# A change to a kernel

A Trainium2 kernel in raw Bass. Each change is traced through the code before it is run; then its result is given, and at the end why.

## The inputs

From the reference program:

~~~python
kernel_name = 'mk_sandwich_d2_jaxref_r4_fe0d1c'
~~~

The reference program's inputs, by name, type and shape:

~~~text
L0_attn_X: float32 [8, 512, 256]
L0_attn_Wq: float32 [512, 256]
L0_attn_Wk: float32 [512, 256]
L0_attn_Wv: float32 [512, 256]
L0_attn_Wo: float32 [256, 512]
L0_attn_lq1: float32 [16, 16]
L0_attn_lk1: float32 [16, 16]
L0_attn_lq2: float32 [16, 16]
L0_attn_lk2: float32 [16, 16]
L0_attn_rms_scale: float32 [32]
L0_ffn_wqkv: float32 [2, 256, 1536]
L0_ffn_q_scale: float32 [2, 64]
L0_ffn_k_scale: float32 [2, 64]
L0_ffn_wo: float32 [2, 512, 256]
L0_ffn_ln_g: float32 [2, 256]
L0_ffn_ln_b: float32 [2, 256]
L0_ffn_w1: float32 [2, 256, 1364]
L0_ffn_b1: float32 [2, 1364]
L0_ffn_w2: float32 [2, 682, 256]
L0_ffn_b2: float32 [2, 256]
L1_attn_Wqk_t: float32 [256, 256]
L1_attn_Wv_t: float32 [256, 256]
L1_attn_Wo_t: float32 [256, 256]
L1_attn_tau_t: float32 [16, 1, 1]
L1_attn_Wqk_c: float32 [256, 256]
L1_attn_Wv_c: float32 [256, 256]
L1_attn_Wo_c: float32 [256, 256]
L1_attn_tau_c: float32 [8, 1, 1]
L1_attn_ln1_w: float32 [256]
L1_attn_ln1_b: float32 [256]
L1_attn_ln2_w: float32 [256]
L1_attn_ln2_b: float32 [256]
L1_attn_gamma1: float32 [256]
L1_attn_gamma2: float32 [256]
L1_ffn_gate_w: float32 [256, 8]
L1_ffn_w1: float32 [8, 256, 512]
L1_ffn_b1: float32 [8, 512]
L1_ffn_ln1_g: float32 [8, 512]
L1_ffn_ln1_b: float32 [8, 512]
L1_ffn_w2: float32 [8, 512, 256]
L1_ffn_b2: float32 [8, 256]
L1_ffn_ln_g: float32 [256]
L1_ffn_ln_b: float32 [256]
~~~

## The kernel

This version passes the check below. Parts that the changes do not touch are left out, as marked.

~~~python
import concourse.bass as bass
from concourse import mybir
from contextlib import ExitStack
fp32 = mybir.dt.float32
fp32r = mybir.dt.float32r
bf16 = mybir.dt.bfloat16
ALU = mybir.AluOpType
ACT = mybir.ActivationFunctionType
AX = mybir.AxisListType
B, N, D = 8, 512, 256
P = 128
NT = N // P
KD = D // P
EPS = 1e-5
class Stage:
    def __init__(self, nc, name, side):
# ... lines 17 to 23 stand in the diff
        return Signal(self.ctx, self.nc, self.name + name, per_batch)
    def close(self):
        self.ctx.close()
        self.nc.clear_and_free_semaphores(self.ctx.semaphores)
# ... lines 28 to 30 left out
        self.sem = nc.alloc_semaphore(name=name)
        ctx.semaphores.append(self.sem)
        self.per_batch = per_batch
    def at(self, b, k):
        b, ahead = b if isinstance(b, tuple) else (b, 0)
        return b * self.per_batch + (ahead * self.per_batch + k)
def standing_wait(eng, sem, value, passed):
    eng.wait_ge(sem, value)
    eng.sem_inc(passed, 1)
class Order:
    def __init__(self, eng, steps, b):
        self.eng, self.steps, self.b, self.n = eng, steps, b, 0
    def __call__(self, ins, standing=None):
        self.n += 1
        ins.then_inc(self.steps.sem, 1)
        self.eng.wait_ge(self.steps.sem, self.steps.at(self.b, self.n))
        if standing is not None:
            self.eng.sem_inc(standing, 1)
# ... lines 49 to 52 left out
        last = nc.vector.bn_stats(stats[:, t, :], src)
    link(last, standing=passed)
    for t in range(len(srcs)):
        last = nc.vector.bn_aggr(mv[:, t, :], stats[:, t, :])
    return last
class InverseRoots:
# ... lines 59 to 70 left out
    def wait(self, eng, b, k):
        eng.wait_ge(self.ready.sem, self.ready.at(b, k + 1))
def normalise(nc, dst, src, mv, rstd, t):
    return nc.vector.tensor_scalar(dst, src, mv[:, t, 0:1], rstd[:, t:t + 1], ALU.subtract, ALU.mult)
def column(vec, p=P):
    return vec.rearrange("(n p) -> p n", p=p)
def differential_attention(nc, side, ident, x_dram, out_dram, normed_dram, wq, wk, wv, wo, lam_vecs, rms_scale, con):
    H, DH, M = 16, 16, 2
    D2 = M * DH * H
    HV = M * DH
    G = D2 // P
    J = 2
    HJ = H // J
    HG = H // G
    TILES = J * 2 * M
    K_ALL = 4 * DH
    SLOTS = 8
# ... lines 88 to 112 left out
    sb, signal, ctx = own.sb, own.flag, own.ctx
    def run(following):
        x_in = sb("x_in", [P, NT, D])
        x_res = sb("x_res", [P, NT, D])
# ... lines 117 to 119 left out
        halves = sb("halves", [P, 4, J, M, N], fp32r)
        packed_qk = sb("packed_qk", [P, 2, SLOTS, M, N], fp32r)
        v = sb("v", [P, NT, H, 2 * HV])
        probs_c0 = sb("probs_c0", [P, 2, M, N])
        probs_c13 = sb("probs_c13", [P, M, 6 * P])
# ... lines 125 to 128 left out
        oT = sb("oT", [P, G, N])
        wq_sb, wk_sb = sb("wq", [P, KD, M, H, DH]), sb("wk", [P, KD, M, H, DH])
        wv_sb = sb("wv", [P, KD, D2])
        wo_sb = sb("wo", [P, G, D])
# ... lines 133 to 139 left out
        maxima_of = sb("maxima", [P, 2, 2, M, NT])
        max_half = sb("max_half", [2 * M * NT, 2, 2, P], fp32r)
        inv = sb("inv", [P, NT, M])
# ... lines 143 to 145 left out
        o_group = [o[:, :, j * P:(j + 1) * P].rearrange("p t (h d) -> p t h d", d=HV) for j in range(G)]
# ... lines 147 to 161 left out
        x_loaded, res_loaded = signal("x_loaded", 16), signal("res_loaded", 16)
# ... lines 163 to 181 left out
        half_made, filled = signal("half_made"), signal("filled")
# ... lines 183 to 192 left out
        def batches(eng, before, body, drain):
# ... lines 194 to 210 left out
        def _(sp):
# ... lines 212 to 218 left out
            sp.dma_start(x_res[:, :, :], x_v[0]).then_inc(res_loaded.sem, 16)
            def pack(b, hd):
                slot, j, r = hd % SLOTS, hd // HJ, DH * (hd % HJ)
                for n, pair in enumerate((slice(0, 3, 2), slice(0, 4, 3), slice(1, 3, 1), slice(1, 4, 2))):
                    sp.dma_start(packed_qk[DH * n:DH * (n + 1), :, slot, :, :].bitcast(fp32),
                                 halves[r:r + DH, pair, j, :, :].bitcast(fp32)).then_inc(packed[slot].sem, 16)
# ... lines 225 to 235 left out
            def store(b):
                sp.wait_ge(y_ready.sem, y_ready.at(b, 1))
                sp.dma_start(out_v[b], x_res[:, :, :]).then_inc(stored.sem, 16)
# ... lines 239 to 242 left out
            def body(b, live):
# ... lines 244 to 256 left out
                if -1 in live:
                    store_normed(b - 1)
                    sp.dma_start(x_res[:, :, :], x_v[b]).then_inc(res_loaded.sem, 16)
# ... lines 260 to 269 left out
        def _(pool):
# ... lines 271 to 295 left out
            def add_residual(b):
                standing_wait(pool, res_loaded.sem, res_loaded.at(b, 16), passed_pool.sem)
                standing_wait(pool, y_normed.sem, y_normed.at(b, 1), passed_pool.sem)
                nc.gpsimd.tensor_tensor(x_res[:, :, :], x_res[:, :, :], y[:, :, :], ALU.add).then_inc(y_ready.sem, 1)
# ... lines 300 to 324 left out
            def before():
# ... lines 326 to 328 left out
                nc.gpsimd.memset(packed_qk[K_ALL:K_ALL + 32, 1, :, :, :].bitcast(fp32), 1.0).then_inc(filled.sem, 1)
                pool.wait_ge(filled.sem, 1)
                nc.gpsimd.memset(v[:, :, :, :], 0.0).then_inc(filled.sem, 1)
                pool.wait_ge(filled.sem, 2)
                nc.gpsimd.memset(v[:, :, :, HV:HV + 1], 1.0).then_inc(filled.sem, 1)
                pool.wait_ge(filled.sem, 3)
                nc.gpsimd.memset(mask[:, 0:(NT - 1) * P], 0.0).then_inc(filled.sem, 1)
                pool.wait_ge(filled.sem, 4)
            batches(pool, before, body, lambda b: body(b, (-1,)))
        @block.tensor
        def _(pe):
# ... lines 340 to 388 left out
            def project_out(b, t):
                if t == 0:
                    pe.wait_ge(oT_ready.sem, oT_ready.at(b, G))
# ... lines 392 to 475 left out
            def before():
# ... lines 477 to 480 left out
                pe.wait_ge(filled.sem, 4)
# ... lines 482 to 487 left out
        def _(act):
# ... lines 489 to 535 left out
            def maximum_high(b, p, live):
# ... lines 537 to 542 left out
                nc.scalar.copy(max_half[:, p % 2, 0, :], bank("m", p)[0:2 * M * NT, 0:P]).then_inc(max_high.sem, 1)
# ... lines 544 to 574 left out
            def before():
# ... lines 576 to 579 left out
                act.wait_ge(filled.sem, 4)
# ... lines 581 to 585 left out
        def _(dve):
# ... lines 587 to 596 left out
            def split_low(b, n):
                dve.wait_ge(highs.sem, highs.at(b, n + 1))
                w, j = 2 * (n // 2 % 2), n // 4
                nc.vector.tensor_tensor(halves[:, w + 1, j, n % 2, :], bank("q", n)[:, :],
                                        halves[:, w, j, n % 2, :].bitcast(fp32), ALU.subtract).then_inc(lows.sem, 1)
# ... lines 602 to 614 left out
            def maximum_low(b, p):
                dve.wait_ge(max_high.sem, max_high.at(b, p + 1))
                nc.vector.tensor_tensor(max_half[:, p % 2, 1, :], bank("m", p)[0:2 * M * NT, 0:P],
                                        max_half[:, p % 2, 0, :].bitcast(fp32), ALU.subtract).then_inc(max_low.sem, 1)
# ... lines 619 to 669 left out
            def add_last(b):
                dve.wait_ge(res_loaded.sem, res_loaded.at(b, 16))
                dve.wait_ge(y_normed.sem, y_normed.at(b, 1))
                nc.vector.tensor_tensor(x_res[:, :, :], x_res[:, :, :], y[:, :, :], ALU.add).then_inc(y_ready.sem, 1)
# ... lines 674 to 720 left out
            def set_up():
# ... lines 722 to 728 left out
                nc.vector.tensor_reduce(lam_s[:, :, :], lam_pr.rearrange("p n (h d) -> p n h d", d=DH),
                                        AX.X, ALU.add).then_inc(setup_order.sem, 1)
# ... lines 731 to 739 left out
            def before():
# ... lines 741 to 750 left out
                dve.wait_ge(filled.sem, 4)
# ... lines 752 to 758 left out
def window_attention(nc, side, ident, x_dram, out_dram, layer, w, con):
    H, DH = 8, 64
# ... lines 761 to 783 left out
    sb, signal, ctx = own.sb, own.flag, own.ctx
# ... lines 785 to 800 left out
    def ahead_sync(sp):
        sp.dma_start(x_in[:, :, :], x_v[0]).then_inc(x_loaded.sem, 16)
        for dst, src in first:
            sp.dma_start(dst, src).then_inc(first_in.sem, 16)
    def run(following):
        x_res = sb("x_res", [P, NT, D])
# ... lines 807 to 829 left out
        tables_in, weights_in, made, made_pool = signal("tables_in"), signal("weights_in"), signal("made"), signal("made_pool")
        res_loaded, stored = signal("res_loaded", 16), signal("stored", 16)
# ... lines 832 to 849 left out
        def batches(eng, before, body, drain):
# ... lines 851 to 858 left out
        def _(sp):
# ... lines 860 to 863 left out
            sp.dma_start(x_res[:, :, :], x_v[0]).then_inc(res_loaded.sem, 16)
# ... lines 865 to 876 left out
            def body(b, live, more):
                move_v(b, live)
                if -1 in live:
                    store(b)
                    sp.dma_start(x_res[:, :, :], x_v[b]).then_inc(res_loaded.sem, 16)
# ... lines 882 to 897 left out
        def _(pool):
            nc.gpsimd.memset(hT[:, 1, 0:1], 0.0)
            nc.gpsimd.memset(neg_half[:, :], -0.5).then_inc(made_pool.sem, 1)
            pool.wait_ge(made_pool.sem, 1)
            def normalise_heads(b, n):
# ... lines 903 to 908 left out
                heads = rope[:, n, :].rearrange("p (h d) -> p h d", d=DH)
# ... lines 910 to 933 left out
        def _(pe):
# ... lines 935 to 1065 left out
            def bank_free_before(kind, n):
                earlier = [use for use in order[:order.index((kind, n))] if AT[use] % 2 == AT[kind, n] % 2]
                if earlier:
# ... lines 1069 to 1072 left out
                    else:
                        free = {"h": hT_ready, "q": qk_read, "v": v_ready}[last]
                        pe.wait_ge(free.sem, k + 1)
# ... lines 1076 to 1083 left out
        def _(act):
            act.wait_ge(made_pool.sem, 1)
# ... lines 1086 to 1169 left out
        def _(dve):
# ... lines 1171 to 1203 left out
            def add_residual(after, half):
                b = ref(after, -1)
                dve.wait_ge(y_psum.sem, y_psum.at(b, half + 1))
                if half == 0:
                    dve.wait_ge(res_loaded.sem, res_loaded.at(b, 16))
# ... lines 1209 to 1221 left out
            def maxima(b, s):
                dve.wait_ge(scores_ready.sem, scores_ready.at(b, s + 1))
                nc.vector.tensor_reduce(neg_max[:, s % SETS, :], ps_s[s % 2][:, :, :].rearrange("p r (t n) -> p (r t) n", n=W),
                                        AX.X, ALU.max, negate=True).then_inc(max_ready.sem, 1)
# ... lines 1226 to 1247 left out
            def drain(b):
                step(b, 0, (-1,))
                following.ahead_vector(dve)
# ... lines 1251 to 1254 left out
    own.ahead_sync, own.run = ahead_sync, run
    return own
def gated_ffn(nc, side, ident, y_dram, x_dram, out_dram, layer, w, con, cleared=None):
    HID = 682
# ... lines 1259 to 1262 left out
    LAST = layer == 1
    own = Stage(nc, f"f{layer}_", side)
    sb, signal, ctx = own.sb, own.flag, own.ctx
    shifted = sb("shifted", [P, NT, D])
    y_res = sb("y_res", [P, NT, D])
    x_res = sb("x_res", [P, NT, D])
# ... lines 1269 to 1281 left out
    weights_in, made_pool = signal("weights_in"), signal("made_pool")
# ... lines 1283 to 1298 left out
    part = lambda c: min(P, HID - c * P)
    loads = []
    for lo, n, at in ((0, 0, 0), (HID, 1, G_AT)):
# ... lines 1302 to 1318 left out
    def ahead_sync(sp):
        load(sp, 0)
        with nc.allow_non_contiguous_dma(reason="a few small vectors, once"):
            for dst, src in loads:
                sp.dma_start(dst, src).then_inc(weights_in.sem, 16)
        sp.dma_start(y_res[:, :, :], y_v[0]).then_inc(y_res_in.sem, 16)
        if LAST:
            sp.dma_start(x_res[:, :, :], x_v[0]).then_inc(x_res_in.sem, 16)
    def ahead_gpsimd(pool):
# ... lines 1328 to 1331 left out
        nc.gpsimd.memset(neg_half[:, :], -0.5).then_inc(made_pool.sem, 1)
        pool.wait_ge(made_pool.sem, 1)
# ... lines 1334 to 1343 left out
    def ahead_vector(dve):
        dve.wait_ge(made_pool.sem, 1)
        take_stats(dve, 0)
        norm_input(dve, 0)
    def run(following):
# ... lines 1349 to 1354 left out
        def _(sp):
# ... lines 1356 to 1368 left out
            for b in range(B):
                if b == 1:
                    sp.wait_ge(arrived.sem, 16)
                if b + 1 < B:
# ... lines 1373 to 1378 stand in the diff
                if b + 1 < B:
                    sp.wait_ge(y_taken.sem, y_taken.at(b, 1))
                    if not LAST:
                        store(b)
# ... lines 1383 to 1389 stand in the diff
        @block.gpsimd
        def _(pool):
            def norm_output(b):
                roots.step(pool, b, 0, rstd_y[:, :], mv_y[:, :, 1], EPS, neg_half[:, :])
# ... lines 1394 to 1396 left out
                for t in range(NT):
                    last = nc.gpsimd.tensor_scalar(out_sb[:, t, :], yn[:, t, :], mv_y[:, t, 0:1], rstd_y[:, t:t + 1],
                                                   ALU.subtract, ALU.mult)
                last.then_inc(normed.sem, 1)
                pool.wait_ge(normed.sem, normed.at(b, 1))
                pool.wait_ge(x_res_in.sem, x_res_in.at(b, 16))
                nc.gpsimd.tensor_tensor(out_sb[:, :, :], out_sb[:, :, :], x_res[:, :, :], ALU.add).then_inc(y_ready.sem, 1)
            for b in range(B):
                if LAST and b >= 1:
# ... lines 1406 to 1416 stand in the diff
            if LAST:
                roots.step(pool, B - 1, 0, rstd_y[:, :], mv_y[:, :, 1], EPS, neg_half[:, :])
        @block.tensor
        def _(pe):
# ... lines 1421 to 1445 left out
            for b in range(B):
# ... lines 1447 to 1453 left out
                for c in range(CK):
                    m = part(c)
# ... lines 1456 to 1490 left out
        def _(dve):
# ... lines 1492 to 1495 left out
            def multiply(b, c):
                m = part(c)
# ... lines 1498 to 1503 left out
            def add_output(b):
                dve.wait_ge(y_psum.sem, y_psum.at(b, 1))
                dve.wait_ge(biased.sem, biased.at(b, 1))
                if LAST:
# ... lines 1508 to 1518 left out
            for b in range(B):
                for c in range(CK):
                    multiply(b, c)
                    if c == 0 and LAST and b >= 1:
# ... lines 1523 to 1526 left out
                        norm_input(dve, b + 1)
                    if c == 4:
                        dve.wait_ge(y_res_in.sem, y_res_in.at(b, 16))
# ... lines 1530 to 1536 stand in the diff
                roots.wait(dve, b, 0)
                out = following.handed
                for t in range(NT):
# ... lines 1540 to 1543 left out
                nc.vector.tensor_tensor(out[:, :, :], out[:, :, :], x_res[:, :, :], ALU.add).then_inc(y_ready.sem, 1)
            if LAST:
# ... lines 1546 to 1548 left out
    own.ahead_sync, own.ahead_vector, own.ahead_gpsimd, own.run = ahead_sync, ahead_vector, ahead_gpsimd, run
    return own
def diffusion_attention(nc, side, ident, x_dram, out_dram, w, con):
    H, DH = 16, 16
    CH, CDH = 8, 32
    ROWS = 32
    HG = P // ROWS
    G = H // HG
    GS = HG * NT
    STEPS = H * NT
    CHUNKS = STEPS // HG
    LAG = 22
    K_ALL = 4 * DH + 4
    C = float(DH) ** -0.5
# ... lines 1563 to 1574 stand in the diff
             38: [("g", 1, -1)], 39: [("q", 1, 1)], 40: [("c", 0, -1)], 42: [("c", 1, -1), ("t", 0, 0)],
             43: [("free", 18, Y), ("free", 19, Y), ("free", 20, Y), ("R", 2, Y)], 44: [("r", 0, -1)],
# ... lines 1577 to 1603 stand in the diff
        RING_USES.append(("s", s, 0))
        for use in EXTRA.get(s, ()):
            (HELD_USES if use[0] in "qnr" else RING_USES).append(use)
    RING_USES += [("free", 0, 0)] * (-len(RING_USES) % RING)
# ... lines 1608 to 1613 left out
    sb, signal, ctx = own.sb, own.flag, own.ctx
# ... lines 1615 to 1619 left out
    packed_qk, v = sb("packed_qk", [P, 2, H, N], fp32r), sb("v", [P, NT, H, ROWS])
    wqk_in, wqk = sb("wqk_in", [P, KD, H, DH]), sb("wqk", [P, KD, H, 2, DH])
    ln = sb("ln", [P, 4, KD])
    q_scale = sb("q_scale", [P, G])
    tau_n, n_sign, n_take = sb("tau_n", [16, 2]), sb("n_sign", [16, 2]), sb("n_take", [16, 2])
    rows, ones = sb("rows", [P, 4]), sb("ones", [P, P])
# ... lines 1626 to 1630 left out
    gamma = sb("gamma", [P, 2, D])
    tau_c = sb("tau_c", [P, KD])
    block_mask = sb("block_mask", [P, P])
    first_in, rest_in, made, made_pool = signal("first_in"), signal("rest_in"), signal("made"), signal("made_pool")
# ... lines 1635 to 1640 stand in the diff
    for n, name in enumerate(("ln1_w", "ln1_b", "ln2_w", "ln2_b")):
        first.append((ln[:, n, :], column(w[name])))
    per_group = w["tau_t"].rearrange("(j r) a c -> r (j a c)", r=HG)
    for r in range(HG):
        first.append((q_scale[ROWS * r:ROWS * r + ROWS, :], per_group[r].partition_broadcast(ROWS)))
# ... lines 1646 to 1661 left out
    def ahead_sync(sp):
        sp.dma_start(x_in[:, :, :], x_v[0]).then_inc(x_loaded.sem, 16)
        with nc.allow_non_contiguous_dma(reason="a few small vectors, once"):
            for dst, src in first:
                sp.dma_start(dst, src).then_inc(first_in.sem, 16)
            for dst, src in rest:
                sp.dma_start(dst, src).then_inc(rest_in.sem, 16)
# ... lines 1669 to 1681 left out
    def norm_input(pool, b, prior):
        standing_wait(pool, in_order.sem, in_order.at(b, 5), passed_pool.sem)
        if prior:
            standing_wait(pool, hT_psum.sem, hT_psum.at(ref(b, -1), KD), passed_pool.sem)
        for t in range(NT):
# ... lines 1687 to 1699 stand in the diff
        norm_in(pool, 0)
        norm_input(pool, 0, False)
    def input_stats(dve, b, t, prior):
        if t == 0:
            dve.wait_ge(x_loaded.sem, x_loaded.at(b, 16))
        last = nc.vector.bn_stats(stats_in[:, t, :], x_in[:, t, :])
# ... lines 1706 to 1713 left out
    def ahead_vector(dve):
        dve.wait_ge(made_pool.sem, 3)
# ... lines 1716 to 1721 left out
        nc.vector.tensor_copy(wqk[:, :, :, :, :].rearrange("p k h m d -> p (k h) m d"),
                              wqk_in[:, :, :, :].rearrange("p k h d -> p (k h) d").unsqueeze(2)
                              .to_broadcast([P, KD * H, 2, DH])).then_inc(made.sem, 1)
        dve.wait_ge(made.sem, 2)
    def run(following):
        x_res = sb("x_res", [P, NT, D])
# ... lines 1728 to 1739 left out
        mean_kept, rstd_kept = sb("mean_kept", [P, NT]), sb("rstd_kept", [P, NT])
# ... lines 1741 to 1756 left out
        res_loaded, stored = signal("res_loaded", 16), signal("stored", 16)
        h_made, hT_ready = signal("h_made"), signal("hT_ready", KD)
        q_psum, q_high, keys_high, q_split = signal("q_psum", G), signal("q_high", G), signal("keys_high", G), signal("q_split", G)
        squared = signal("squared", G)
        n_psum, n_high, n_split = signal("n_psum", 2), signal("n_high", 2), signal("n_split", 2)
        packed = [signal(f"packed{hd}", 32) for hd in range(H)]
        n_packed = [signal(f"n_packed{j}", 32) for j in range(G)]
        max_packed = [signal(f"max_packed{j}", 16) for j in range(G)]
        v_psum, v_ready = signal("v_psum", G // 2), signal("v_ready", G // 2)
        scores_ready, max_ready = signal("scores_ready", STEPS), signal("max_ready", STEPS)
        max_doubled, max_psum, max_high, max_split = signal("max_doubled", G), signal("max_psum", G), signal("max_high", G), signal("max_split", G)
        scoresT_ready, exp_done, pv_done = signal("scoresT_ready", STEPS), signal("exp_done", STEPS), signal("pv_done", CHUNKS)
        sumsT_ready, sums_psum, inverted, o_ready = (signal("sumsT_ready", G), signal("sums_psum", G),
                                                     signal("inverted", G), signal("o_ready", G))
# ... lines 1771 to 1782 left out
        def batches(eng, before, body, drain):
            before()
            body(0, (0, 1))
            with eng.Fori(1, B - 1) as b:
                body(b, (-1, 0, 1))
            body(B - 1, (-1, 0, X))
# ... lines 1789 to 1793 left out
        def _(sp):
            def pack(b, j, prior):
# ... lines 1796 to 1798 left out
                for r in range(HG):
                    hd, at = HG * j + r, ROWS * r
                    for n, pair in enumerate((slice(0, 3, 2), slice(1, 3, 1))):
                        sp.dma_start(packed_qk[ROWS * n:ROWS * (n + 1), :, hd, :].bitcast(fp32),
                                     halves[at:at + ROWS, pair, j % 2, :].bitcast(fp32)).then_inc(packed[hd].sem, 16)
            def pack_norms(b, j):
                sp.wait_ge(n_split.sem, n_split.at(b, j // 2 + 1))
                at = 8 * (j % 2)
                for side in range(2):
                    row = 2 * ROWS + 2 * side
                    sp.dma_start(packed_qk[row:row + 2, side, HG * j:HG * (j + 1), :].bitcast(fp32),
                                 norms[at:at + 8, :].bitcast(fp32)).then_inc(n_packed[j].sem, 16)
            def store(b):
                standing_wait(sp, y_ready.sem, y_ready.at(b, 1), passed.sem)
                sp.dma_start(out_v[b], x_res[:, :, :]).then_inc(stored.sem, 16)
                standing_wait(sp, stored.sem, stored.at(b, 16), passed.sem)
            def load_residual(b):
                sp.dma_start(x_res[:, :, :], x_v[b]).then_inc(res_loaded.sem, 16)
# ... lines 1817 to 1833 left out
            sp.wait_ge(made_pool.sem, 1)
# ... lines 1835 to 1839 left out
            body(0, (0, 1), True)
            with sp.Fori(1, B - 2) as b:
                body(b, (-1, 0, 1), True)
            body(B - 2, (-1, 0, 1), False)
# ... lines 1844 to 1854 stand in the diff
            load_residual(B - 1)
            following.early_landed(sp)
        @block.gpsimd
        def _(pool):
            pool.wait_ge(arrived.sem, 16)
            def make_h(b):
                standing_wait(pool, res_loaded.sem, res_loaded.at(b, 16), passed_pool.sem)
                for t in range(NT):
                    last = nc.gpsimd.tensor_scalar(h[:, t, :], x_res[:, t, :], mean_kept[:, t:t + 1], rstd_kept[:, t:t + 1],
                                                   ALU.subtract, ALU.mult)
                last.then_inc(h_made.sem, 1)
            def keep(b, prior):
                if prior:
                    standing_wait(pool, h_made.sem, h_made.at(ref(b, -1), 1), passed_pool.sem)
                nc.gpsimd.tensor_copy(mean_kept[:, :], mv_in[:, :, 0])
                nc.gpsimd.tensor_copy(rstd_kept[:, :], rstd_in[:, :]).then_inc(kept.sem, 1)
                standing_wait(pool, kept.sem, kept.at(b, 1), passed_pool.sem)
            def root_between(b):
                roots.step(pool, b, 0, rstd[:, :], mv[:, :, 1], EPS, neg_half[:, :])
                standing_wait(pool, roots.ready.sem, roots.ready.at(b, 1), passed_pool.sem)
            def norm_output(b):
                roots.step(pool, b, 1, rstd[:, :], mv[:, :, 1], EPS, neg_half[:, :])
                standing_wait(pool, roots.ready.sem, roots.ready.at(b, 2), passed_pool.sem)
                for t in range(NT):
                    last = nc.gpsimd.tensor_scalar(y[:, t, :], h[:, t, :], mv[:, t, 0:1], rstd[:, t:t + 1],
                                                   ALU.subtract, ALU.mult)
                last.then_inc(y_normed.sem, 1)
                standing_wait(pool, y_normed.sem, y_normed.at(b, 1), passed_pool.sem)
                nc.gpsimd.tensor_tensor(x_res[:, :, :], x_res[:, :, :], y[:, :, :], ALU.add).then_inc(y_ready.sem, 1)
            def body(b, live):
                if -1 in live:
                    make_h(ref(b, -1))
# ... lines 1887 to 1891 left out
                if -1 in live:
                    root_between(ref(b, -1))
                    norm_output(ref(b, -1))
            def turn_last(b):
# ... lines 1896 to 1913 stand in the diff
            batches(pool, lambda: None, lambda b, live: turn_last(b) if X in live else body(b, live), drain)
        @block.tensor
        def _(pe):
            pe.wait_ge(first_in.sem, 16 * len(first))
            pe.wait_ge(made.sem, 2)
            def bank_free(b, kind, n, live):
                uses, apart = (HELD_USES, 1) if kind in "qnr" else (RING_USES, RING)
                at = AT[kind, n] - apart
                while True:
                    last, k, d = uses[at % len(uses)]
                    d += at // len(uses)
                    if d in live and last != "free":
# ... lines 1926 to 1960 left out
                elif last == "G":
                    pe.wait_ge(following.early_read.sem, following.early_read.at(k, 1))
                elif last == "R":
# ... lines 1964 to 1979 left out
            def turn_outputs(b, k):
                pe.wait_ge(o_ready.sem, o_ready.at(b, G // KD * (k + 1)))
# ... lines 1982 to 2005 left out
            def scores(b, s):
# ... lines 2007 to 2011 left out
                nc.tensor.matmul(bank("s", s)[:, :], packed_qk[0:K_ALL, 0, hd, i * P:(i + 1) * P],
                                 packed_qk[0:K_ALL, 1, hd, :], start=True, stop=True).then_inc(scores_ready.sem, 1)
            def scores_again(b, u, prior):
# ... lines 2015 to 2022 left out
                nc.tensor.matmul(ps_again[u % 2][:, :], packed_qk[0:K_ALL + 2, 1, hd, c * P:(c + 1) * P],
                                 packed_qk[0:K_ALL + 2, 0, hd, :], start=True, stop=True).then_inc(scoresT_ready.sem, 1)
            def weigh(b, q, prior):
                g, c = q // NT, q % NT
                pe.wait_ge(exp_done.sem, exp_done.at(b, HG * (q + 1)))
                if c == 0:
# ... lines 2029 to 2031 left out
                    elif prior:
                        pe.wait_ge(sumsT_ready.sem, sumsT_ready.at(ref(b, -1), G))
                for r in range(HG):
                    last = nc.tensor.matmul(ps_o[ROWS * r:ROWS * (r + 1), :], v[:, c, HG * g + r, :], probsT[:, q % 2, r, :],
# ... lines 2036 to 2132 left out
        def _(act):
            act.wait_ge(first_in.sem, 16 * len(first))
            act.wait_ge(made.sem, 2)
            act.wait_ge(made_pool.sem, 3)
# ... lines 2137 to 2163 left out
            def evacuate_v(b, f, prior):
# ... lines 2165 to 2167 left out
                heads = 2 * HG
                nc.scalar.copy(v[:, :, heads * f:heads * (f + 1), 0:DH],
                               bank("v", f)[:, :].rearrange("p (t h d) -> p t h d", t=NT, d=DH)).then_inc(v_ready.sem, 1)
# ... lines 2171 to 2179 left out
            def copy_sums(b, g, prior):
# ... lines 2181 to 2183 left out
                elif prior:
                    act.wait_ge(sums_psum.sem, sums_psum.at(ref(b, -1), G))
# ... lines 2186 to 2266 left out
        def _(dve):
# ... lines 2268 to 2274 left out
            def split_q(b, j):
                dve.wait_ge(q_high.sem, q_high.at(b, j + 1))
                dve.wait_ge(keys_high.sem, keys_high.at(b, j + 1))
                nc.vector.scalar_tensor_tensor(halves[:, 1, j % 2, :], bank("q", j)[:, :], q_scale[:, j:j + 1],
                                               halves[:, 0, j % 2, :].bitcast(fp32), ALU.mult, ALU.subtract)
                nc.vector.scalar_tensor_tensor(halves[:, 2, j % 2, :], bank("q", j)[:, :], rows[:, 1:2],
                                               keys_half[:, :].bitcast(fp32), ALU.mult, ALU.subtract)\
                  .then_inc(q_split.sem, 1)
            def split_norms(b, half, prior):
# ... lines 2284 to 2291 left out
                nc.vector.scalar_tensor_tensor(norms[:, :], bank("n", half)[0:16, :], n_take[:, half:half + 1],
                                               norms_half[:, :].bitcast(fp32), ALU.mult, ALU.subtract)\
                  .then_inc(n_split.sem, 1)
            def maxima(b, s, prior):
                g = s // GS
                dve.wait_ge(scores_ready.sem, scores_ready.at(b, s + 1))
                if s % GS == 0:
                    if g >= 2:
                        dve.wait_ge(max_psum.sem, max_psum.at(b, g - 1))
                    elif prior:
                        dve.wait_ge(max_psum.sem, max_psum.at(ref(b, -1), G + g - 1))
                nc.vector.tensor_reduce(neg_max[:, g % 2, 0, s % GS:s % GS + 1], bank("s", s)[:, :], AX.X,
# ... lines 2304 to 2307 left out
            def split_maxima(b, g, prior):
# ... lines 2309 to 2311 left out
                elif prior:
                    dve.wait_ge(max_packed[G - 1].sem, max_packed[G - 1].at(ref(b, -1), 16))
                nc.vector.scalar_tensor_tensor(maxima_split[:, :], bank("m", g)[0:2 * GS, 0:P], rows[0:2 * GS, 1:2],
                                               max_half[:, :].bitcast(fp32), ALU.mult, ALU.subtract)\
                  .then_inc(max_split.sem, 1)
            def combine(b, g):
# ... lines 2318 to 2320 left out
                heads = bank("t", g)[:, :].rearrange("p (t r d) -> p t r d", t=NT, d=ROWS)
                nc.vector.reciprocal(inv[:, :, :], heads[:, :, :, DH]).then_inc(inverted.sem, 1)
                dve.wait_ge(inverted.sem, inverted.at(b, g + 1))
                nc.vector.tensor_tensor(o[:, :, g * HG * DH:(g + 1) * HG * DH].rearrange("p t (r d) -> p t r d", d=DH),
                                        heads[:, :, :, 0:DH], inv[:, :, :].unsqueeze(3).to_broadcast([P, NT, HG, DH]),
                                        ALU.mult).then_inc(o_ready.sem, 1)
            def add_outputs(b, half, kind, psum, added):
                dve.wait_ge(psum.sem, psum.at(b, half + 1))
                if kind == "y" and half == 0:
                    dve.wait_ge(h_made.sem, h_made.at(b, 1))
# ... lines 2331 to 2359 left out
            def channel_logits(b):
# ... lines 2361 to 2370 left out
                nc.vector.tensor_reduce(cmax[:, :], logits[:, :, :], AX.X, ALU.max, negate=True)\
# ... lines 2372 to 2378 left out
            def extras(b, uses, live):
                for kind, n, d in uses:
# ... lines 2381 to 2403 left out
                    elif kind == "T":
# ... lines 2405 to 2409 left out
                        elif n == (2, 0):
                            dve.wait_ge(n_psum.sem, n_psum.at(b, 0))
                        following.early_norm(dve, n[0], n[1])
                    elif kind == "S":
# ... lines 2414 to 2419 stand in the diff
                        following.ahead_norm(dve)
                    elif kind == "q":
                        split_q(at, n)
# ... lines 2423 to 2426 left out
            def step(b, s, live):
                extras(b, BEFORE_MAX.get(s, ()), live)
                if 0 in live:
                    maxima(b, s, -1 in live)
                extras(b, AFTER_MAX.get(s, ()), live)
            def before():
                for s in range(STEPS):
                    extras(-1, [use for use in AFTER_MAX.get(s, ()) if use[0] != "i"], (1,))
                scale_weights()
# ... lines 2436 to 2441 stand in the diff
                    last = normalise(nc, y[:, t, :], h[:, t, :], mv, rstd, t)
                last.then_inc(y_normed.sem, 1)
                dve.wait_ge(y_normed.sem, y_normed.at(b, 1))
                nc.vector.tensor_tensor(following.handed[:, :, :], x_res[:, :, :], y[:, :, :], ALU.add).then_inc(y_ready.sem, 1)
            def drain(b):
                for s in range(STEPS):
                    step(b, s, (-1, Y))
# ... lines 2449 to 2451 left out
    own.ahead_sync, own.ahead_vector, own.ahead_gpsimd, own.run = ahead_sync, ahead_vector, ahead_gpsimd, run
    own.ahead_fill = ahead_fill
    return own
def expert_mixture(nc, side, ident, x_dram, out_dram, sorted_dram, mixed_dram, w, con):
    E, H = 8, 512
    KH = H // P
    TILES = B * NT
    ROWS = B * N
    BLOCKS = 2 * TILES + E - 1
    SPARE = E * ROWS
# ... lines 2462 to 2464 left out
    sb, signal, ctx = own.sb, own.flag, own.ctx
# ... lines 2466 to 2473 left out
    ones, before_me = sb("ones", [P, P]), sb("before_me", [P, P])
# ... lines 2475 to 2487 left out
    gates_in, made_pool = signal("gates_in"), signal("made_pool")
# ... lines 2489 to 2501 left out
    gates = [(gate_w[:, :, :], w["gate_w"].rearrange("(k p) e -> p k e", p=P)),
             (ones[:, :], con["all_ones"]), (before_me[:, :], con["before_me"]), (iota[:, :], con["iota"]),
             (regions[:, :], con["regions"]), (block_starts[:, :], con["block_starts"]),
             (numbers[:, :], con["block_numbers"]), (goals[:, :], con["goals"]), (up_to[:, :, :], con["up_to"])]
    def ahead_sync(sp):
        for dst, src in gates:
            sp.dma_start(dst, src).then_inc(gates_in.sem, 16)
    def ahead_load(sp):
        sp.dma_start(x[EARLY][:, :, :], x_v[EARLY]).then_inc(x_loaded.sem, 16)
    def ahead_fill(pool):
        nc.gpsimd.memset(counts[:, 0, :], 0.0)
        nc.gpsimd.memset(neg_half[:, :], -0.5).then_inc(made_pool.sem, 1)
        pool.wait_ge(made_pool.sem, 1)
# ... lines 2515 to 2545 left out
        last = nc.vector.bn_stats(early_stats[:, t, :], lent_x[c % 2][:, t, :])
# ... lines 2547 to 2552 left out
    def early_root(pool, c):
        early_roots.step(pool, c, 0, early_rstd[:, c, :], early_mv[:, c, :, 1], EPS, neg_half[:, :])
    def early_norm(dve, c, half):
        if half == 0:
            if c == 0:
                dve.wait_ge(gates_in.sem, 16 * len(gates))
                dve.wait_ge(made_pool.sem, 1)
# ... lines 2560 to 2642 left out
    def early_scatter(pool, c, first, last):
        if first == 0:
            pool.wait_ge(early_placed.sem, early_placed.at(c, 1))
        for n in range(first, last):
            nc.gpsimd.indirect_dma_start(sorted_dram[:, :], bass.IndirectOffsetOnAxis(ap=place[:, c, n:n + 1], axis=0),
                                         lent_h[c][:, n % NT, :], None).then_inc(early_sorted.sem, 16)
    def early_landed(sp):
        sp.wait_ge(early_sorted.sem, early_sorted.at(EARLY, 0))
    def run(following):
# ... lines 2652 to 3008 left out
        def _(dve):
# ... lines 3010 to 3112 left out
            def normalise_hidden(j):
# ... lines 3114 to 3116 left out
                nc.vector.tensor_scalar(zn[:, j % 2, :], z[:, j % 2, :], mv[:, j % 2, 0:1], rstd[:, j % 2, :],
                                        ALU.subtract, ALU.mult).then_inc(zn_ready.sem, 1)
# ... lines 3119 to 3183 left out
    own.ahead_sync, own.ahead_load, own.ahead_fill, own.ahead_root, own.run = ahead_sync, ahead_load, ahead_fill, ahead_root, run
    own.ahead_stats, own.ahead_norm = (lambda dve: input_stats(dve, EARLY)), (lambda dve: norm_input(dve, EARLY))
    own.lend, own.early_load, own.early_statistics, own.early_root, own.early_norm = (lend, early_load, early_statistics,
                                                                                      early_root, early_norm)
    own.early_turn, own.early_copy, own.early_weigh, own.early_select = early_turn, early_copy, early_weigh, early_select
    own.early_exponential, own.early_rank, own.early_places = early_exponential, early_rank, early_places
    own.early_scatter, own.early_landed = early_scatter, early_landed
    own.early_copied, own.early_read, own.early_rank_read = early_copied, early_read, early_rank_read
    return own
def build(nc, a, con, out):
# ... lines 3194 to 3198 left out
    rows = nc.dram_tensor("rows_dram", (8 * B * N + P, D + 2), fp32).ap()
# ... lines 3200 to 3212 left out
        following = stages[0]("left")
# ... lines 3214 to 3230 left out
    before, own = np.where(k < q, low, 0.0), np.where(k > q, low, 0.0)
# ... lines 3232 to 3283 left out
~~~

## The check

Each version is built for the chip and then run in the instruction-level simulator with its race detector on. The run must end, and the outputs must be finite and agree with the reference within bounds. A version can fail by a data race, a semaphore race, a deadlock, NaN or inf, wrong values, a read of memory that it has not written, or a refusal by the build. The simulator fills memory that was never written with NaN and refuses most reads of bytes that still belong to an earlier tile.

## Change 1, to the kernel above

~~~diff
--- before.py
+++ after.py
@@ -17,7 +17,7 @@
         self.nc, self.name, self.side = nc, name, side
         self.ctx = ExitStack()
         self.ctx.semaphores = []
-        self.ahead_sync = self.ahead_vector = self.ahead_gpsimd = self.ahead_fill = lambda eng: None
+        self.ahead_sync = self.ahead_vector = self.ahead_gpsimd = self.ahead_fill = lambda eng, part=0: None
     def sb(self, name, shape, dt=fp32):
         return self.ctx.enter_context(self.nc.sbuf_tensor(self.name + name, shape, dt, side=self.side))
     def flag(self, name, per_batch=1):
@@ -1373,6 +1373,8 @@
                     sp.wait_ge(hn_ready.sem, hn_ready.at(b, 1))
                     load(sp, b + 1)
                 clear(b)
+                if b == B - 3:
+                    following.ahead_sync(sp)
                 if LAST and b >= 1:
                     store(b - 1)
                     sp.dma_start(x_res[:, :, :], x_v[b]).then_inc(x_res_in.sem, 16)
@@ -1383,7 +1385,6 @@
                     sp.dma_start(y_res[:, :, :], y_v[b + 1]).then_inc(y_res_in.sem, 16)
             if cleared is not None:
                 sp.dma_start(cleared[B * B * N:, :], zeros[:, 0:D + 2]).then_inc(zeros_out.sem, 16)
-            following.ahead_sync(sp)
             store(B - 1)
             if cleared is not None:
                 sp.wait_ge(zeros_out.sem, 16 * (B + 1))
@@ -1406,11 +1407,11 @@
                     norm_output(b - 1)
                 if b + 1 < B:
                     roots_in.step(pool, b + 1, 0, rstd[:, :], mv[:, :, 1], EPS, neg_half[:, :])
-                if b + 3 == B:
-                    if LAST:
+                if b < B - 2:
+                    if LAST and b >= 1:
                         pool.wait_ge(y_ready.sem, y_ready.at(b - 1, 1))
                     pool.wait_ge(roots_in.ready.sem, roots_in.ready.at(b + 1, 1))
-                    following.ahead_fill(pool)
+                    following.ahead_fill(pool, b)
             if LAST:
                 pool.wait_ge(y_ready.sem, y_ready.at(B - 2, 1))
             following.ahead_gpsimd(pool)
@@ -1530,7 +1531,7 @@
                         nc.vector.tensor_tensor(y_res[:, :, :], y_res[:, :, :],
                                                 b2[:, :].unsqueeze(1).to_broadcast([P, NT, D]), ALU.add)\
                           .then_inc(biased.sem, 1)
-                    if c == 2 and b + 1 == B:
+                    if c == 2 and b + 2 == B:
                         following.ahead_vector(dve)
                 add_output(b)
             def norm_last(b):
@@ -1563,12 +1564,12 @@
     CC = float(N) ** -0.5
     X, Y = -100, -200
     EXTRA = {0: [("m", 3, -1), ("H", (0, 0), Y), ("H", (0, 1), Y), ("free", 1, Y), ("free", 2, Y)], 2: [("q", 2, 0)],
-             4: [("free", 3, Y), ("G", 0, Y), ("free", 4, Y), ("free", 5, Y)], 7: [("q", 3, 0)],
-             8: [("H", (1, 0), Y), ("H", (1, 1), Y), ("free", 6, Y), ("free", 7, Y)], 10: [("t", 2, -1)],
-             12: [("n", 1, 0)], 13: [("o", 0, -1)], 14: [("R", 0, Y), ("G", 1, Y), ("free", 8, Y), ("free", 9, Y)],
-             16: [("m", 0, 0)], 23: [("free", 10, Y), ("R", 1, Y), ("free", 11, Y), ("free", 12, Y)],
-             26: [("v", 1, 0), ("t", 3, -1)], 27: [("o", 1, -1)], 28: [("h", 0, 1)], 29: [("y", 0, -1)],
-             30: [("y", 1, -1)],
+             4: [("free", 3, Y), ("G", 0, Y), ("free", 4, Y), ("free", 5, Y)],
+             7: [("q", 3, 0), ("H", (1, 0), Y), ("H", (1, 1), Y), ("free", 6, Y), ("free", 7, Y)],
+             10: [("t", 2, -1)], 12: [("n", 1, 0), ("G", 1, Y), ("R", 0, Y), ("free", 8, Y), ("free", 9, Y)],
+             13: [("o", 0, -1)], 16: [("m", 0, 0)],
+             22: [("free", 10, Y), ("R", 1, Y), ("free", 11, Y), ("free", 12, Y)], 26: [("v", 1, 0), ("t", 3, -1)],
+             27: [("o", 1, -1)], 28: [("h", 0, 1)], 29: [("y", 0, -1)], 30: [("y", 1, -1)],
              31: [("free", 13, Y), ("H", (2, 0), Y), ("free", 14, Y), ("H", (2, 1), Y), ("h", 1, 1)],
              32: [("m", 1, 0)], 33: [("q", 0, 1)],
              34: [("free", 15, Y), ("free", 16, Y), ("G", 2, Y), ("free", 17, Y)], 37: [("g", 0, -1)],
@@ -1577,27 +1578,27 @@
              45: [("w", 0, -1)], 46: [("d", 0, -1)], 47: [("w", 1, -1)], 48: [("m", 2, 0)], 50: [("n", 0, 1)],
              51: [("x", 0, -1)], 53: [("z", 0, -1)], 54: [("z", 1, -1)], 58: [("t", 1, 0)], 60: [("v", 0, 1)]}
     AFTER_EXP = {1: [("m", 3, -1), ("H", (0, 0), Y), ("H", (0, 1), Y)], 3: [("q", 2, 0)], 4: [("k", 2, 0)],
-                 8: [("s", 2, -1), ("q", 3, 0)], 9: [("k", 3, 0), ("H", (1, 0), Y), ("H", (1, 1), Y)],
-                 11: [("P", 0, Y)], 13: [("n", 1, 0)], 14: [("o", 0, -1)], 17: [("m", 0, 0)], 20: [("P", 1, Y)],
+                 8: [("s", 2, -1), ("q", 3, 0), ("H", (1, 0), Y), ("H", (1, 1), Y)], 9: [("k", 3, 0)],
+                 10: [("P", 0, Y)], 13: [("n", 1, 0)], 14: [("o", 0, -1)], 17: [("m", 0, 0)], 19: [("P", 1, Y)],
                  24: [("s", 3, -1)], 27: [("v", 1, 0)], 28: [("o", 1, -1)], 29: [("h", 0, 1)],
                  31: [("H", (2, 0), Y), ("H", (2, 1), Y)], 32: [("h", 1, 1)], 33: [("m", 1, 0)], 34: [("q", 0, 1)],
                  35: [("k", 0, 1)], 38: [("g", 0, -1)], 39: [("g", 1, -1), ("P", 2, Y)], 40: [("s", 0, 0)],
                  41: [("c", 0, -1), ("q", 1, 1)], 42: [("k", 1, 1)], 43: [("c", 1, -1)], 46: [("w", 0, -1)],
                  48: [("w", 1, -1), ("e", 0, -1)], 49: [("m", 2, 0)], 51: [("n", 0, 1)], 52: [("x", 0, -1)],
                  56: [("s", 1, 0)], 61: [("v", 0, 1)]}
-    BEFORE_MAX = {0: [("T", (1, 0), Y), ("T", (1, 1), Y), ("T", (1, 2), Y), ("T", (1, 3), Y)], 2: [("m", 3, -1)],
-                  11: [("t", 2, -1)], 18: [("m", 0, 0)], 27: [("t", 3, -1)], 30: [("y", 0, -1)], 31: [("y", 1, -1)],
-                  34: [("m", 1, 0)], 43: [("t", 0, 0)], 45: [("r", 0, -1)], 47: [("l", 0, -1)],
+    BEFORE_MAX = {2: [("m", 3, -1)], 11: [("t", 2, -1)], 18: [("m", 0, 0)], 27: [("t", 3, -1)], 30: [("y", 0, -1)],
+                  31: [("y", 1, -1)], 34: [("m", 1, 0)], 43: [("t", 0, 0)], 45: [("r", 0, -1)], 47: [("l", 0, -1)],
                   50: [("m", 2, 0), ("f", 0, -1)], 54: [("z", 0, -1)], 55: [("z", 1, -1)], 59: [("t", 1, 0)]}
-    AFTER_MAX = {2: [("N", (1, 0), Y), ("N", (1, 1), Y)], 5: [("q", 2, 0), ("S", 0, Y)], 10: [("q", 3, 0)],
-                 11: [("L", 0, Y)], 14: [("n", 1, 0), ("S", 1, Y)], 15: [("i", 0, 1)], 16: [("i", 1, 1)],
-                 17: [("i", 2, 1)],
-                 18: [("i", 3, 1), ("T", (2, 0), Y), ("T", (2, 1), Y), ("T", (2, 2), Y), ("T", (2, 3), Y)],
-                 20: [("T", (0, 0), X)], 21: [("T", (0, 1), X)], 22: [("T", (0, 2), X)], 23: [("T", (0, 3), X)],
-                 27: [("L", 1, Y), ("N", (2, 0), Y), ("N", (2, 1), Y)], 31: [("a", 0, -1)],
-                 32: [("a", 1, -1), ("U", 0, Y)], 34: [("g", 0, -1)], 35: [("S", 2, Y), ("V", 0, Y)],
-                 36: [("q", 0, 1)], 38: [("N", (0, 0), X)], 40: [("N", (0, 1), X)], 43: [("q", 1, 1), ("L", 2, Y)],
-                 52: [("n", 0, 1)], 55: [("b", 0, -1)], 56: [("b", 1, -1)]}
+    AFTER_MAX = {5: [("q", 2, 0), ("S", 0, Y)], 10: [("q", 3, 0)], 12: [("L", 0, Y)], 14: [("n", 1, 0), ("S", 1, Y)],
+                 15: [("i", 0, 1)], 16: [("i", 1, 1)],
+                 17: [("i", 2, 1), ("T", (2, 0), Y), ("T", (2, 1), Y), ("T", (2, 2), Y), ("T", (2, 3), Y)],
+                 18: [("i", 3, 1), ("M", 0, Y)], 27: [("L", 1, Y), ("N", (2, 0), Y), ("N", (2, 1), Y)],
+                 28: [("T", (0, 0), X)], 29: [("T", (0, 1), X)], 31: [("a", 0, -1)], 32: [("a", 1, -1), ("U", 0, Y)],
+                 33: [("T", (0, 2), X)], 34: [("g", 0, -1)], 35: [("T", (0, 3), X), ("S", 2, Y), ("V", 0, Y)],
+                 36: [("q", 0, 1)], 37: [("T", (1, 0), X)], 38: [("T", (1, 1), X)], 39: [("T", (1, 2), X)],
+                 40: [("T", (1, 3), X)], 41: [("N", (0, 0), X)], 43: [("q", 1, 1), ("L", 2, Y)],
+                 44: [("N", (0, 1), X)], 46: [("N", (1, 0), X)], 47: [("N", (1, 1), X)], 52: [("n", 0, 1)],
+                 55: [("b", 0, -1)], 56: [("b", 1, -1)]}
     RING = 4
     RING_USES, HELD_USES = [], []
     for s in range(STEPS):
@@ -1635,6 +1636,7 @@
     x_loaded, stats_linked, in_order = signal("x_loaded", 16), signal("stats_linked"), signal("in_order", 5)
     hn_ready, kept, hT_psum = signal("hn_ready"), signal("kept"), signal("hT_psum", KD)
     passed_pool, passed_dve = signal("passed_pool", 0), signal("passed_dve", 0)
+    filled = signal("filled")
     roots_in = InverseRoots(ctx, nc, "c_roots_in", 1)
     first = []
     first.append((wqk_in[:, :, :, :], w["Wqk_t"].rearrange("(k p) (h d) -> p k h d", p=P, d=DH)))
@@ -1687,13 +1689,19 @@
             last = nc.gpsimd.tensor_scalar(hn[:, t, :], x_in[:, t, :], mv_in[:, t, 0:1], rstd_both[:, t:t + 1],
                                            ALU.subtract, ALU.mult)
         last.then_inc(hn_ready.sem, 1)
-    def ahead_fill(pool):
-        nc.gpsimd.memset(packed_qk[2 * ROWS:3 * ROWS, :, :, :].bitcast(fp32), 1.0).then_inc(made_pool.sem, 1)
-        pool.wait_ge(made_pool.sem, 1)
-        nc.gpsimd.memset(ones[:, :], 1.0)
-        nc.gpsimd.memset(v[:, :, :, :], 0.0).then_inc(made_pool.sem, 1)
-        pool.wait_ge(made_pool.sem, 2)
-        nc.gpsimd.memset(v[:, :, :, DH:DH + 1], 1.0)
+    FILLS = 6
+    def ahead_fill(pool, part):
+        heads = range(part * H // FILLS, (part + 1) * H // FILLS)
+        for hd in heads:
+            nc.gpsimd.memset(packed_qk[2 * ROWS:3 * ROWS, :, hd, :].bitcast(fp32), 1.0).then_inc(filled.sem, 1)
+        pool.wait_ge(filled.sem, (part + 1) * H // FILLS)
+        if part < FILLS - 1:
+            return
+        nc.gpsimd.memset(ones[:, :], 1.0).then_inc(made_pool.sem, 1)
+        for t in range(NT):
+            nc.gpsimd.memset(v[:, t, :, :], 0.0).then_inc(filled.sem, 1)
+        pool.wait_ge(filled.sem, H + NT)
+        nc.gpsimd.memset(v[:, :, :, DH:DH + 1], 1.0).then_inc(made_pool.sem, 1)
         nc.gpsimd.memset(neg_half[:, :], -0.5).then_inc(made_pool.sem, 1)
         pool.wait_ge(made_pool.sem, 3)
     def ahead_gpsimd(pool):
@@ -1844,11 +1852,11 @@
             for j in (2, 3):
                 pack(B - 1, j, True)
                 pack_norms(B - 1, j)
-            following.ahead_sync(sp)
             sp.wait_ge(hn_ready.sem, hn_ready.at(B - 1, 1))
             following.early_load(sp, 0)
             sp.wait_ge(hT_psum.sem, hT_psum.at(B - 1, KD))
             following.early_load(sp, 1)
+            following.ahead_sync(sp)
             following.early_load(sp, 2)
             following.ahead_load(sp)
             store(B - 2)
@@ -1896,18 +1904,17 @@
                 make_h(b - 1)
                 keep(b, True)
                 following.ahead_fill(pool)
+                root_between(b - 1)
                 following.early_root(pool, 0)
-                root_between(b - 1)
+                following.early_root(pool, 1)
                 norm_output(b - 1)
             def drain(b):
-                following.early_root(pool, 1)
-                make_h(b - 1)
-                following.early_scatter(pool, 0, 0, 3)
+                following.early_scatter(pool, 0, 0, 2 * NT)
                 following.early_root(pool, 2)
-                following.early_scatter(pool, 0, 3, 2 * NT)
+                following.early_scatter(pool, 1, 0, 5)
                 root_between(b - 1)
                 following.ahead_root(pool)
-                following.early_scatter(pool, 1, 0, 2 * NT)
+                following.early_scatter(pool, 1, 5, 2 * NT)
                 following.early_scatter(pool, 2, 0, 2 * NT)
                 roots.step(pool, b - 1, 1, rstd[:, :], mv[:, :, 1], EPS, neg_half[:, :])
                 standing_wait(pool, roots.ready.sem, roots.ready.at(b - 1, 2), passed_pool.sem)
@@ -2414,6 +2421,8 @@
                         following.early_select(dve, n, bank("G", n))
                     elif kind == "L":
                         following.early_places(dve, n, bank("R", n))
+                    elif kind == "M":
+                        make_last(b - 1)
                     elif kind == "U":
                         following.ahead_stats(dve)
                     elif kind == "V":
@@ -2436,6 +2445,12 @@
             def body(b, live):
                 for s in range(STEPS):
                     step(b, s, live)
+            def make_last(b):
+                dve.wait_ge(res_loaded.sem, res_loaded.at(b, 16))
+                for t in range(NT):
+                    last = nc.vector.tensor_scalar(h[:, t, :], x_res[:, t, :], mean_kept[:, t:t + 1], rstd_kept[:, t:t + 1],
+                                                   ALU.subtract, ALU.mult)
+                last.then_inc(h_made.sem, 1)
             def norm_last(b):
                 roots.wait(dve, b, 1)
                 for t in range(NT):
~~~

### Trace

1. Hunks in order.
 - Stage: the default `ahead_*` lambda gains `part=0`.
 - FFN sync: `following.ahead_sync(sp)` moves from after the loop to `b == B - 3`.
 - FFN pool: `following.ahead_fill(pool, b)` runs for b = 0..5 instead of once at b = 5.
 - FFN vector: `following.ahead_vector(dve)` moves from b = 7 to b = 6.
 - Diffusion tables: EXTRA, AFTER_EXP, BEFORE_MAX and AFTER_MAX are rescheduled, with T(1,*) and N(1,*) moved from Y to X and a new use `("M", 0, Y)`.
 - New semaphore `filled`.
 - `ahead_fill` is split into six parts.
 - Diffusion sync: `ahead_sync` goes after `early_load(sp, 1)`.
 - Diffusion pool: roots and scatters are reordered, and `make_h(b - 1)` leaves the drain.
 - Vector: `make_last` writes `h` from `x_res`, `mean_kept` and `rstd_kept`, and increments `h_made`.

2. Lambda and callers. `following.ahead_fill(pool, b)` meets the default (two parameters) or the diffusion `ahead_fill(pool, part)`. The expert's `ahead_fill(pool)` is called with one argument in `turn_last`. Signatures agree.

3. Fill by parts, H = 16, FILLS = 6. The bounds `part * 16 // 6` are 0, 2, 5, 8, 10, 13, 16. Part 0 fills heads 0–1 and waits 2. Part 3 fills heads 8–9 and waits 10. Part 5 fills 13–15 and waits 16. All 16 heads of rows 64–95 are written. Then four memsets of `v[:, t]` bring `filled` to 20 = `H + NT`, and the column of ones follows that wait, so the WAW on `v` is ordered. `made_pool` takes +1 from `ones`, +1 from the column and +1 from `neg_half`: 3, as `dve.wait_ge(made_pool.sem, 3)` expects. Does `sp.wait_ge(made_pool.sem, 1)` still cover the packed rows? The first increment is issued only after `filled` reached 16, so yes.

4. Pool waits in the FFN. For b = 0 the `y_ready` wait is skipped; for b >= 1 it is `y_ready.at(b - 1, 1)`, incremented by `norm_output(b - 1)` just above on the same queue. `roots_in.ready.at(b + 1, 1)` follows the `roots_in.step` just above. Neither depends on later pool work. The memory belongs to the following stage, built before `run`.

5. `ahead_sync` at b = 5. It reads the next stage's `x_v[0]`, which is this stage's output batch 0. Is that store finished? With LAST, iterations 1..4 issued stores 0..3. The wait inside `store` and the one before `out_sb` is rewritten are left out, but single-buffered `out_sb` is rewritten for batches 1..3, which needs store 0 ended. Without LAST, stores 0..4 are issued before this point. Nothing printed shows an open race here.

6. `ahead_vector` at b = 6, c = 2. It waits `made_pool` 3, given by pool at b = 5, and `x_loaded` and `first_in`, given by sync at b = 5. Could it need `ahead_gpsimd`, which comes after `y_ready` of batch 6 and so after this point of the vector queue? The printed waits are `made_pool`, `x_loaded` and `made` 2. Lines 1716–1721 are left out, but the roots and `norm_input` consume the vector's statistics, not the reverse. No cycle shows.

7. Turn B−1 (X). Vector does T(0,0) at 28 and T(0,1) at 29, "a" at 31 and 32, T(0,2) at 33, "g" at 34, T(0,3) at 35, T(1,*) at 37–40, N(0,0) at 41, N(0,1) at 44, N(1,*) at 46–47. Pool does `root_between(b - 1)`, `early_root` 0, `early_root` 1, `norm_output`. `root_between` needs the statistics after "a" (32), and "g" at 34 may wait on it; `early_root` 0 needs T(0,3) at 35, after "g". Keeping the old pool order would have closed a cycle; the swap removes it. `early_root` 1 needs step 40 and serves 46. `norm_output` needs steps 55–56, after all of these. No cycle.

8. Sync order there: `early_load` 0 after `hn_ready(B-1)`, `early_load` 1 after `hT_psum(B-1)`. That transpose is ("h", *, 1) of turn B−2, so the `hT_psum` wait ahead of `early_load` 1 does not itself need turn B−1. `ahead_sync` then brings `gates_in`, which N(0,0) waits for; sync reaches it with no vector step after 41 needed. `early_load` 2 follows.

9. N(1,*) now writes the second lent buffer in turn B−1 rather than the drain. Is that buffer still read by batch B−1? The binding of the lent buffers and the waits ahead of `elif n == (2, 0)` are left out. By step 46 vector has waited `scores_ready` for 46, so PE reads issued before it, such as v's projection at 26, are over: the Trainium skill on TensorE says matmuls complete in program order. A DMA or scalar reader could not be closed from print. This stays a residual risk.

10. Drain on the ring. EXTRA 7 holds four ring uses (H, H, free, free; q is held), EXTRA 12 four (G1, R0, free, free), EXTRA 22 four. Each group stays a multiple of RING = 4, so the later bank phase is kept. R0's bank four places back is ("t", 2), read by vector at 11; L0 at 12 follows it. G1's bank goes back through dead "s" and free slots. ("o", 0) at 13 lands four after R0, and waits for the read by L0 at 12. ACT copies H(1) at 8, before G1 at 12; P0 at 10 follows S0 at 5. All progress forward.

11. Drain on pool: scatter 0 needs L0 (12); `early_root` 2 needs T(2) (17); scatter 1 needs L1 (27); `root_between` needs 32 and feeds 34; `ahead_root` needs U (32) and feeds V (35). N(2,0) at 27 needs `early_root` 2, which lies before scatter 1. No pool item needs a vector step beyond one that waits for it.

12. `make_last(7)` at step 18. Are `mean_kept` and `rstd_kept` ordered for vector, which does not wait for `kept` of batch 7? Pool runs `keep(7)`, waits `kept`, then `norm_output(6)` increments `y_ready`; sync's `store(6)` waits `y_ready`, then `stored`, then `load_residual(7)`; vector waits `res_loaded.at(b, 16)`. The chain covers both tensors, and also pool's reads of the old `h` and `x_res`. Its `h_made` increment follows pool's for batch 6 by the same chain, and the "y" wait at 30 comes after 18. The function is defined before the drain calls it.

13. Could `make_last` wait for ever? `y_ready(6)` needs steps 55–56 of turn 7, already issued by vector. Sync reaches `store(B - 2)` after `early_load` 2 and `ahead_load`; the former's buffer is released by N(0,1) at 44 of that turn. No cycle.

14. Weighing. The riskiest printed access is vector's read of `mean_kept` with no direct wait; `dve.wait_ge(res_loaded.sem, res_loaded.at(b, 16))` closes it through pool's `y_ready`. The only open point is the owner of the lent buffer at N(1,*), where a data race would be the failure. The forecast is a pass.

Verdict before the run: it passes the check (chance of passing: 71 in 100).

### Result

The version deadlocked.

~~~text
DeadlockException: Deadlock detected!
simulate(): machine quiescent with 6 timeline(s) still parked — deadlock:
  Core 0: DVE waits for PE, PE waits for DVE.
  The program has branches, so an instruction said to be still to come may never run.
  Core 0: DVE is stuck at I-29142 (EventSemaphore, just before kernel.py:2329): c_sums_psum (Sem201) is 31 and must be >= 32. PE I-27080 (Matmult, kernel.py:2052) would add 1, but comes 4 instructions after I-27076, where PE is stuck.
  Core 0: PE is stuck at I-27076 (EventSemaphore, just before kernel.py:2052): d_early_rank_read (Sem130) is 1 and must be >= 2. DVE I-29147 (TensorTensor, kernel.py:2642) would add 1, but comes 3 instructions after I-29142, where DVE is stuck; 1 more instruction would add to it.
  Core 0: SP is stuck at I-29288 (UnconditionalBranch, just after kernel.py:1824): d_early_sorted (Sem151) is 128 and must be >= 384. PL I-25209 (DMACopy, kernel.py:2662) would add 16, but comes 1 instruction after I-25208, where PL is stuck; 15 more instructions would add to it.
  Core 0: PL is stuck at I-25208 (RegisterMove, just before kernel.py:2662): d_early_placed (Sem132) is 1 and must be >= 2. DVE I-29157 (TensorCopy, kernel.py:2655) would add 1, but comes 9 instructions after I-29142, where DVE is stuck; 1 more instruction would add to it.
  Core 0: ACT is stuck at I-28089 (TensorCopy, kernel.py:2204): c_oT_psum (Sem204) is 15 and must be >= 16. PE I-27086 (Matmult, kernel.py:1990) would add 1, but comes 9 instructions after I-27076, where PE is stuck.
~~~

## Trying a fix

In the drain, DVE stands in `combine` for group 3 of batch 7: `sums_psum` 31, needing 7 * 4 + 4 = 32. PE, four instructions before that increment, awaits `early_rank_read` 2, which L1 supplies on DVE. `BEFORE_MAX` 27 runs ("t", 3) before `AFTER_MAX` 27 runs L1: a cycle. Counting `RING_USES` from zero, R1 is 44 and ("t", 3) is 52; at 48 stands ("s", 24), dead in the drain, so `bank_free` reaches R1. Moving the group from 23 to 22 put R1 one place earlier; it had been 45. Step 10 kept only the group's length, not its phase. R1 must leave the bank of ("t", 3). At 45 it follows H(1,0), 17, and precedes H(2,1), 65; moving L1 would alter DVE's order. R0, 28, and G1, 27, show no such cycle.

~~~diff
--- before.py
+++ after.py
@@ -1569,5 +1569,5 @@
              10: [("t", 2, -1)], 12: [("n", 1, 0), ("G", 1, Y), ("R", 0, Y), ("free", 8, Y), ("free", 9, Y)],
              13: [("o", 0, -1)], 16: [("m", 0, 0)],
-             22: [("free", 10, Y), ("R", 1, Y), ("free", 11, Y), ("free", 12, Y)], 26: [("v", 1, 0), ("t", 3, -1)],
+             22: [("free", 10, Y), ("free", 11, Y), ("R", 1, Y), ("free", 12, Y)], 26: [("v", 1, 0), ("t", 3, -1)],
              27: [("o", 1, -1)], 28: [("h", 0, 1)], 29: [("y", 0, -1)], 30: [("y", 1, -1)],
              31: [("free", 13, Y), ("H", (2, 0), Y), ("free", 14, Y), ("H", (2, 1), Y), ("h", 1, 1)],
~~~

With R1 at place 45, the walk from ("t", 3) passes dead or free places to ("o", 0) at 32, read after step 14. R1 waits for H(1,0), copied at step 8; H(2,1) at step 31 waits for L1 at 27. The group keeps four members, so all other banks stay. The remaining risk is a fault later in the drain or in the expert stage, which the run had not reached, or a left-out wait tied to the old places. Chance of passing: 83 in 100.

The patched version passed the check.

The run confirms that R1 at place 45 ends the wait cycle, and that the rest of the drain and the expert stage pass the check; the patched version was not run on a chip. The patch cures the fault. It adds no wait, keeps every entry under the step that the change gave it, and restores R1's old place. It gives up no printed part of the change, and no other printed place needs mending.

## Why change 1 failed

The deciding rule is in the code: `bank_free` steps back by `RING` places, skips `free` and every use that is not live in this pass, and waits for the reader of the first live use that it meets. The lines that step back and the wait for "R" are left out; the start of the loop is printed, and the message that PE waits for `d_early_rank_read` bears the reading out. That reader must not come, on its own queue, after a wait for the use being placed, nor depend on that use through another queue.

In the passing kernel the group stood after s23, and R1's bank came next to H(2, 1), which the vector queue does not need before L1. A chip would hang too: the waits cannot be satisfied, which the Trainium skill on hangs lists as a cause.

The trace in hindsight. Step 10 went wrong. It counted `EXTRA` 22 only as a group of four ("so the later bank phase is kept"), followed R0 and its neighbours, and ended "All progress forward" without placing R1. A group of four keeps the phase of later uses; it does not keep R1's own bank once the group moves from after s23 to after s22. The forward scan made there for R0, made for R1 as well, would have landed eight places later on ("t", 3, -1). The patched version only swaps R1 with the free entry behind it.

Step 11's account of the pool order holds; it takes from step 10 that L1 at 27 is reached. Step 9's open buffer question was not what failed, so step 14's "The only open point is the owner of the lent buffer" was false: R1's bank was open too.

To carry over. When entries of a bank-ring schedule move, place every use whose place changes and find the live uses before and after it in its bank, skipping entries dead in that pass. For each such pair, check that the reader which frees the bank after the earlier use does not depend on the later use, be it by a wait ahead of it on its own queue or through another queue.
